# A change to a kernel

A Trainium2 kernel in raw Bass. Each change is traced through the code before it is run; then its result is given, and at the end why.

## The inputs

From the reference program:

~~~python
kernel_name = 'mk_metaformer_d1_conv_nchw512_r2_175e06'
~~~

The reference program's inputs, by name, type and shape:

~~~text
x: float32 [2, 256, 32, 32]
L0_conv_q_w1: float32 [128, 256]
L0_conv_q_g1: float32 [128]
L0_conv_q_b1: float32 [128]
L0_conv_q_w2: float32 [128, 128]
L0_conv_q_g2: float32 [128]
L0_conv_q_b2: float32 [128]
L0_conv_k_w1: float32 [128, 512]
L0_conv_k_g1: float32 [128]
L0_conv_k_b1: float32 [128]
L0_conv_k_w2: float32 [128, 128]
L0_conv_k_g2: float32 [128]
L0_conv_k_b2: float32 [128]
L0_conv_v_w: float32 [128, 512]
L0_conv_v_g: float32 [128]
L0_conv_v_b: float32 [128]
L0_conv_o_w: float32 [256, 128]
L0_conv_o_g: float32 [256]
L0_conv_o_b: float32 [256]
L0_ffn_Wg: float32 [256, 8]
L0_ffn_W1: float32 [8, 256, 1024]
L0_ffn_b1: float32 [8, 1024]
L0_ffn_W2: float32 [8, 1024, 256]
L0_ffn_b2: float32 [8, 256]
~~~

## The kernel

This version passes the check below. Parts that the changes do not touch are left out, as marked.

~~~python
from contextlib import ExitStack
import concourse.bass as bass
from concourse import mybir
F32 = mybir.dt.float32
F32R = mybir.dt.float32r
I32 = mybir.dt.int32
U32 = mybir.dt.uint32
ALU = mybir.AluOpType
ACT = mybir.ActivationFunctionType
AX = mybir.AxisListType
P = 128
B, C, N = 2, 256, 1024
TC = 128
KC = C // P
# ... lines 15 to 19 left out
E, H = 8, 1024
HJ = H // P
MBLK = TOK // P
LEAST = 2
BLOCKS = 2 * TOK // P + LEAST * E
TMAX = BLOCKS // 2
WIDE = 3
TILE = WIDE * P
TILES = TMAX + 3
# ... lines 29 to 31 left out
RING = 4
WCOLS = KC * H + HJ * C
# ... lines 34 to 36 left out
def metaformer_kernel(nc, x_tok_d, q1_d, q2_d, k1_d, k2_d, v_d, o_d, aff_d, og_d, ob_d,
                      wg_d, w1_d, b1_d, w2_d, b2_d, out_d):
    ctx = ExitStack()
    with ctx:
# ... lines 41 to 95 left out
        w_hi = [sb(f"w_hi{i}", [P, WCOLS], F32R, s_w) for i in range(2)]
        w_lo = [sb(f"w_lo{i}", [P, WCOLS], F32R, s_w) for i in range(2)]
# ... lines 98 to 105 left out
        h_raw = [sb(f"h_raw{i}", [P, TILE], stack=s_t) for i in range(RING)]
        h_hi = sb("h_hi", [P, HJ, TILE], F32R, s_t)
        h_lo = sb("h_lo", [P, HJ, TILE], F32R, s_t)
        x_hi = sb("x_hi", [P, KC, TILE], F32R, s_t)
        x_lo = sb("x_lo", [P, KC, TILE], F32R, s_t)
        b2b = sb("b2b", [P, E * C], stack=s_t)
        sb("pad", [P, 4 * TOK + 2 * NBLK * TC + 2 * N - (RING + 2 * HJ + 2 * KC) * TILE - E * C], stack=s_t)
# ... lines 113 to 164 left out
        before = sb("before", [P, 2, E + 1])
# ... lines 166 to 172 left out
        flags = sb("flags", [1, E])
        bounds = sb("bounds", [1, 2, E], I32)
# ... lines 175 to 190 left out
        banks = ctx.enter_context(nc.psum_tensor("banks", [P, 8, 512], F32))
# ... lines 192 to 258 left out
        bounds_ready = sem("bounds_ready")
# ... lines 260 to 271 left out
        l2_done = sem("l2_done")
        y_taken = sem("y_taken")
        y_weighted = sem("y_weighted")
        y_free = sem("y_free")
        scores_kept = sem("scores_kept")
        y_added = sem("y_added")
        gathers_begun = sem("gathers_begun")
        scores_begun = sem("scores_begun")
        scores_moved = sem("scores_moved")
        adds_begun = sem("adds_begun")
        third_done = sem("third_done")
        third_taken = sem("third_taken")
        third_free = sem("third_free")
        third_weighted = sem("third_weighted")
        third_added = sem("third_added")
        idx_third_set = sem("idx_third_set")
        whi_done = sem("whi_done")
        w_split = sem("w_split")
        block = ctx.enter_context(nc.Block())
        PROJ = ([(kind, b + i) for b in (0, 2) for kind in ("q1", "q2") for i in range(2)]
                + [(kind, b + i) for b in (0, 2) for kind, i in
                   (("k1", 0), ("v", 0), ("k1", 1), ("v", 1), ("k2", 0), ("k2", 1))])
        AT = {item: n for n, item in enumerate(PROJ)}
        GROUPS = NBLK // BLKU
        CTX_BANK = [6, 6, 6, 0]
        O_BANK = [7, 7, 7, 7, 1, 2, 3, 1]
        XT_BANK = [7, 7, 7, 5, 6, 7, 0, 5]
        LG_BANK, RANK_BANK, INV_BANK, TABLE_BANK = (4, 3), (2, 1), 6, 7
        TURN_BANK = [4, 6, 4, 6]
        DVE_NORMS = 2
# ... lines 302 to 309 stand in the diff
                         w1_d[e].rearrange("(k p) h -> p k h", p=P)).then_inc(w_loaded[e % 2], 16)
            sp.dma_start(raw[:, KC * H:].rearrange("p (j d) -> p j d", j=HJ),
                         w2_d[e].rearrange("(j p) d -> p j d", p=P)).then_inc(w_loaded[e % 2], 16)
        @block.sync
        def _(sp):
            def load_rows(u):
                sp.dma_start(x1[:, u * BLKU:(u + 1) * BLKU, :],
                             x_tok_d[u * UNIT:(u + 1) * UNIT, :].rearrange("(p j) c -> p j c", j=BLKU)
                             ).then_inc(x_loaded[u], 16)
            load_rows(0)
            load_rows(1)
            sp.dma_start(w_q1[:, :, :], q1_d.rearrange("(k p) o -> p k o", p=P)).then_inc(wq_loaded, 16)
            load_rows(2)
            load_rows(3)
            sp.dma_start(w_q2[:, :], q2_d).then_inc(wq_loaded, 16)
            sp.dma_start(aff[:, :], aff_d).then_inc(wq_loaded, 16)
            for dst, src in ((w_k1, k1_d), (w_v, v_d), (w_g, wg_d)):
                sp.dma_start(dst[:, :, :], src.rearrange("(k p) o -> p k o", p=P)).then_inc(conv_loaded, 16)
            for dst, src in ((w_k2, k2_d), (w_o, o_d),
                             (og, og_d.partition_broadcast(P)), (ob, ob_d.partition_broadcast(P))):
                sp.dma_start(dst[:, :], src).then_inc(conv_loaded, 16)
            sp.dma_start(b1t[:, :], b1_d).then_inc(bias_loaded, 16)
            load_expert(sp, 0)
            sp.wait_ge(pv_ready, GROUPS)
            sp.dma_start(b2b[:, :], b2_d.partition_broadcast(P)).then_inc(bias_loaded, 16)
            def store_rows(half):
                sp.wait_ge(xn2_ready, (4, 12)[half])
                sp.wait_ge(xn2_more, 4)
                sp.wait_ge(scores_ready, half + 1)
# ... lines 339 to 349 left out
            for e in range(2, E):
                sp.wait_ge(w_split, HJ * (e - 1))
# ... lines 352 to 355 left out
        def _(pool):
# ... lines 357 to 385 left out
            def row_norm(u):
                pool.wait_ge(rstd_ready, u + 1)
                for i in range(u * BLKU + DVE_NORMS, (u + 1) * BLKU):
                    pool.tensor_scalar(xn2[:, i, 0:C], x1[:, i, :], mv1[:, i, 0:1], rstd1[:, i:i + 1],
                                       ALU.subtract, ALU.mult).then_inc(normed_more, 1)
# ... lines 391 to 396 left out
            def then(ins):
                steps[0] += 1
                ins.then_inc(newton_step, 1)
                pool.wait_ge(newton_step, steps[0])
            def inverse_std(g):
# ... lines 402 to 404 left out
                for _ in range(3):
                    then(pool.tensor_tensor(rt[:, c], y, rhv[:, c], ALU.mult))
                    then(pool.tensor_tensor(rt[:, c], rt[:, c], y, ALU.mult))
                    then(pool.tensor_scalar(rt[:, c], rt[:, c], 1.5, None, ALU.add))
                    then(pool.tensor_tensor(y, rt[:, c], y, ALU.mult))
                pool.tensor_tensor(nmr[:, c], nmean[:, c], y, ALU.mult).then_inc(nmr_ready, 1)
            def token_norm(g):
                pool.wait_ge(nmr_ready, g + 1)
                for i in range(g * BLKU + 2, (g + 1) * BLKU):
                    pool.tensor_scalar(xn2[:, i, 0:C], x1[:, i, :], rstd_i[:, i:i + 1].bitcast(F32), nmr[:, i:i + 1],
                                       ALU.mult, ALU.add).then_inc(xn2_more, 1)
            def expert_scores(half):
                pool.wait_ge(norm_ready, half + 1)
                then(pool.tensor_tensor(topg[:, :, :], topp[:, :, :].rearrange("p i k -> p k i"),
                                        g2[:, :].unsqueeze(1).broadcast_to([P, 2, HALF]), ALU.mult))
                then(pool.tensor_tensor(scored[:, :, :, :], hot_e[:, :, :, :],
                                        topg[:, :, :].unsqueeze(3).broadcast_to([P, 2, HALF, E]), ALU.mult))
                pool.tensor_tensor(xn2[:, half * HALF:(half + 1) * HALF, C:], scored[:, 0, :, :], scored[:, 1, :, :],
                                   ALU.add).then_inc(scores_ready, 1)
            def row_hots(half):
                pool.wait_ge(rq_ready, half + 1)
                if half:
                    pool.wait_ge(inv_ready, half)
                for i in range(POOL_HOTS):
                    pool.tensor_scalar(hot_r[:, 0, i, :], iota_r[:, :], rf[:, 0, i:i + 1], None, ALU.is_equal
                                       ).then_inc(hot_r_ready, 1)
            for g in range(GROUPS):
                inverse_std(g)
                if g < 2:
                    token_norm(g)
# ... lines 435 to 444 stand in the diff
                                            bass.IndirectOffsetOnAxis(ap=idx_in[:, i:i + 1], axis=0)
                                            ).then_inc(x_gathered, 16)
            def keep_scores(n):
                pool.wait_ge(x_gathered, (n + 1) * (16 * WIDE))
                pool.sem_inc(scores_begun, 1)
                pool.tensor_copy(score_next[:, :, :], xg[:, :, C:]).then_inc(scores_kept, 1)
            def move_scores(n):
                pool.wait_ge(scores_kept, n + 1)
                pool.sem_inc(scores_begun, 1)
# ... lines 454 to 464 stand in the diff
            pool.wait_ge(x1_stored, 16)
            def tile(t, wides):
# ... lines 467 to 472 stand in the diff
                                     ).then_inc(idx_third_set, 1)
                    pool.wait_ge(idx_third_set, wides + 1)
                    pool.sem_inc(third_free, 1)
                pool.wait_ge(xg_turned, t + 2)
                gather(t + 2)
                pool.wait_ge(y_added, t * 32 + 16)
                pool.tensor_copy(idx_out[:, :], row_out[:, bass.ds(t, 1), :].rearrange("p a w -> p (a w)")
                                 ).then_inc(idx_out_set, 1)
                pool.wait_ge(idx_out_set, t + 1)
                pool.sem_inc(y_free, 1)
                if wides is not None:
                    pool.wait_ge(third_weighted, wides + 2)
                    pool.sem_inc(adds_begun, 1)
                    pool.indirect_dma_start(out_d, bass.IndirectOffsetOnAxis(ap=idx_third[:, :], axis=0),
                                            y_out[:, 2, :], None, compute_op=ALU.add).then_inc(third_added, 16)
                pool.wait_ge(y_weighted, t + 2)
                pool.sem_inc(adds_begun, 1)
                for i in range(2):
                    pool.indirect_dma_start(out_d, bass.IndirectOffsetOnAxis(ap=idx_out[:, i:i + 1], axis=0),
# ... lines 492 to 499 stand in the diff
                    tile(t0, None)
                with pool.If(more):
                    with pool.Fori(t0 + 1, t1) as t:
                        tile(t, None)
                t0 = t1
                odd0 = odd1
            pool.wait_ge(y_added, t1 * 32 + 16)
            pool.wait_ge(third_added, odd1 * 16 + 16)
            pool.wait_ge(x_gathered, (t1 + 2) * (16 * WIDE))
        @block.scalar
        def _(act):
            act.wait_ge(consts_made, 13)
            act.activation(warm[:, :], eps_c[:, :], ACT.Sqrt)
            def root(u):
                act.wait_ge(var_ready, BLKU * (u + 1))
                act.activation(rstd1[:, u * BLKU:(u + 1) * BLKU], mv1[:, u * BLKU:(u + 1) * BLKU, 1], ACT.Sqrt,
                               bias=eps_c[:, :]).then_inc(std_ready, 1)
            def channels(u):
                act.wait_ge(xn_turned, u + 1)
                act.activation(x_cn[:, :, u * UNIT:(u + 1) * UNIT], banks[:, TURN_BANK[u]:TURN_BANK[u] + 2, :],
                               ACT.Copy).then_inc(xcn_ready, 1)
            def take(kind, u):
                n = AT[kind, u]
                b = u // 2
                act.wait_ge(proj_ready, n + 1)
                if u >= 2:
                    if kind in ("q1", "k1"):
                        act.wait_ge(proj_ready, AT[kind[0] + "2", u - 2] + 1)
                    elif kind == "v":
# ... lines 529 to 610 left out
            def w_high(k):
# ... lines 612 to 614 left out
                act.activation(w_hi[0][:, c], w_raw[0][:, c], ACT.Copy).then_inc(whi_done, 1)
# ... lines 616 to 667 left out
            def x_high(n):
                act.wait_ge(xg_turned, n + 1)
                if not (isinstance(n, int) and n == 0):
                    act.wait_ge(l1_ready, n * HJ)
                act.activation(x_hi[:, :, :], banks[:, 6:8, 0:TILE], ACT.Copy
                               ).then_inc(xhi_done, 1)
            def tile(t, e, width, split):
                w = width * P
                for j in range(HJ):
                    if j == HJ - 1:
                        x_high(t + 1)
                    act.wait_ge(l1_ready, t * HJ + (j + 1))
                    act.wait_ge(h_split, t * HJ + (j + 1))
                    bias = b1t[:, e * HJ + j:e * HJ + j + 1]
                    act.activation(h_raw[j % RING][:, 0:w], banks[:, j % RING, 0:w], ACT.Gelu, bias=bias)
                    act.wait_ge(l2_done, t * HJ + (j + 1))
                    act.activation(h_hi[:, j, 0:w], banks[:, j % RING, 0:w], ACT.Gelu, bias=bias
                                   ).then_inc(gelu_done, 1)
                    if split and e + 1 < E:
                        if j == 0:
                            act.wait_ge(w_loaded[(e + 1) % 2], 32 * ((e + 1) // 2 + 1))
                            act.wait_ge(l2_done, t * HJ + HJ)
                        c = slice(j * PIECE, (j + 1) * PIECE)
                        act.activation(w_hi[(e + 1) % 2][:, c], w_raw[(e + 1) % 2][:, c], ACT.Copy
                                       ).then_inc(whi_done, 1)
            act.sem_inc(gelu_done, RING)
            act.wait_ge(bounds_ready, 2)
            experts = [expert_bounds(act, e) for e in range(E)]
            t0 = 0
# ... lines 697 to 703 stand in the diff
                    tile(t0, e, 2, True)
                with act.If(more):
                    with act.Fori(t0 + 1, t1) as t:
                        tile(t, e, 2, False)
                t0 = t1
        @block.vector
        def _(dve):
            steps = [0]
            def then(ins):
                steps[0] += 1
                ins.then_inc(dve_step, 1)
                dve.wait_ge(dve_step, steps[0])
            dve.memset(ones[:, :], 1.0).then_inc(ones_made, 1)
            dve.wait_ge(consts_made, 13)
            then(dve.tensor_scalar(k_i[:, 0:1], q_i[:, :], MBLK - 1, None, ALU.bitwise_and))
            then(dve.tensor_scalar(k_i[:, 1:2], k_i[:, 0:1], 1, None, ALU.logical_shift_right))
            then(dve.tensor_copy(k_f[:, :], k_i[:, :]))
            then(dve.tensor_tensor(k_col[:, :], k_f[:, 0:1], k_f[:, 1:2], ALU.add))
            dve.tensor_scalar(k_one[:, :], k_f[:, 0:1], 1.0, None, ALU.add).then_inc(dve_step, 1)
            steps[0] += 1
            then(dve.tensor_scalar(k_move[:, :], k_col[:, :], -1.0, 2.0, ALU.mult, ALU.add))
            def row_stats(u):
                dve.wait_ge(x_loaded[u], 16)
                for i in range(u * BLKU, (u + 1) * BLKU):
                    dve.bn_stats(bst1[:, i, :], x1[:, i, :]).then_inc(dve_step, 1)
                steps[0] += BLKU
                for n, i in enumerate(range(u * BLKU, (u + 1) * BLKU)):
                    dve.wait_ge(dve_step, steps[0] - BLKU + n + 1)
                    dve.bn_aggr(mv1[:, i, :], bst1[:, i, :]).then_inc(var_ready, 1)
            def row_norm(u):
# ... lines 734 to 737 left out
                for i in range(u * BLKU, u * BLKU + DVE_NORMS):
                    dve.tensor_scalar(xn2[:, i, 0:C], x1[:, i, :], mv1[:, i, 0:1], rstd1[:, i:i + 1],
                                      ALU.subtract, ALU.mult).then_inc(normed, 1)
            def global_max(b):
                dve.wait_ge(xcn_ready, 2 * b + 2)
                then(dve.tensor_reduce(gmax[:, b, :], x_cn[:, :, b * N:(b + 1) * N], AX.X, ALU.max))
                dve.tensor_scalar(gmax[:, b, :], gmax[:, b, :], -1.0, None, ALU.mult).then_inc(gmax_ready, 1)
            def global_vector(b):
                dve.wait_ge(gexp_ready, KC * (b + 1))
                for k in range(KC):
                    e = expx[k][:, :]
                    then(dve.scalar_tensor_tensor(e, e, 1.0 / N, x_cn[:, k, b * N:(b + 1) * N],
                                                  ALU.mult, ALU.mult, accum_out=gdot[:, b, k:k + 1]))
                then(dve.reciprocal(gsum[:, b, :], gsum[:, b, :]))
                dve.tensor_tensor(gvec[:, b, :], gdot[:, b, :], gsum[:, b, :], ALU.mult).then_inc(gvec_ready, 1)
            def global_bias(b):
                dve.wait_ge(gproj_ready, b + 1)
                dve.tensor_scalar(kbias[:, b:b + 1], banks[:, 4, 2 * b:2 * b + 1], aff[:, 4:5], aff[:, 5:6],
                                  ALU.mult, ALU.add).then_inc(dve_step, 1)
                dve.tensor_scalar(vbias[:, b:b + 1], banks[:, 4, 2 * b + 1:2 * b + 2], aff[:, 8:9], aff[:, 9:10],
                                  ALU.mult, ALU.add).then_inc(gbias_ready, 1)
# ... lines 759 to 771 left out
            def row_max(r):
                dve.wait_ge(s_ready, r + 1)
                then(dve.tensor_reduce(rmax[:, r:r + 1], banks[:, 2 * (r % 2):2 * (r % 2) + 2, :], AX.XY, ALU.max))
                dve.tensor_scalar(rneg[:, r:r + 1], rmax[:, r:r + 1], -SCALE, None, ALU.mult).then_inc(rmax_ready, 1)
# ... lines 776 to 788 left out
            then(dve.tensor_tensor(w_og[:, :], w_o[:, :], og[:, :], ALU.mult))
# ... lines 790 to 803 left out
            def out_taken(n):
# ... lines 805 to 809 left out
                for i in range(2):
                    k = 2 * n + i
                    ins = dve.scalar_tensor_tensor(o_tmp[:, i, :], banks[:, O_BANK[n], i * C:(i + 1) * C],
                                                   rinv[:, k:k + 1], ob[:, :], ALU.mult, ALU.add)
# ... lines 814 to 818 left out
            def out_rows(n):
                dve.wait_ge(o_taken, n + 1)
                dve.wait_ge(dve_step, steps[0])
                for k in (2 * n, 2 * n + 1):
                    dve.scalar_tensor_tensor(x1[:, k, :], o_tmp[:, k % 2, :], 0.0, x1[:, k, :], ALU.max, ALU.add
# ... lines 824 to 835 left out
            def guess_std(g):
                c = slice(g * BLKU, (g + 1) * BLKU)
                dve.tensor_scalar(nmean[:, c], mv[:, c, 0], -1.0, None, ALU.mult).then_inc(dve_step, 1)
                steps[0] += 1
                then(dve.tensor_scalar(rv[:, c], mv[:, c, 1], TOK_EPS, None, ALU.add))
                dve.tensor_scalar(rhv[:, c], rv[:, c], -0.5, None, ALU.mult).then_inc(dve_step, 1)
                steps[0] += 1
                then(dve.tensor_scalar(ri0[:, c], rv[:, c].bitcast(I32), 1, None, ALU.logical_shift_right))
                dve.tensor_scalar(rstd_i[:, c], ri0[:, c], -1.0, float(0x5F3759DF), ALU.mult, ALU.add
# ... lines 845 to 847 left out
            def route_gates(half):
# ... lines 849 to 869 left out
                dve.tensor_tensor(sel[:, :, :].rearrange("p e i -> p i e"), hot_e[:, 0, :, :], hot_e[:, 1, :, :],
                                  ALU.add).then_inc(sel_ready, 1)
                dve.wait_ge(expd, half + 1)
                then(dve.tensor_reduce(g1[:, :], gate[:, :, 0:E], AX.X, ALU.add))
                then(dve.reciprocal(g1[:, :], g1[:, :]))
                then(dve.tensor_tensor(topp[:, :, :], gate[:, :, E:], g1[:, :].unsqueeze(2).broadcast_to([P, HALF, 2]),
                                       ALU.mult))
                then(dve.scalar_tensor_tensor(g2[:, :], topp[:, :, 0], GATE_EPS, topp[:, :, 1], ALU.add, ALU.add))
                dve.reciprocal(g2[:, :], g2[:, :]).then_inc(norm_ready, 1)
            def route_ranks(half):
# ... lines 880 to 884 left out
                then(dve.tensor_tensor_scan(incl[:, :, :].rearrange("p e i -> p (e i)"),
                                            seg[:, :, :].rearrange("p e i -> p (e i)"), bank[:, E * HALF:],
                                            0.0, ALU.mult, ALU.add))
                then(dve.tensor_tensor(incl[:, :, :], incl[:, :, :], run[half][:, :].unsqueeze(2)
                                       .broadcast_to([P, E, HALF]), ALU.add))
                dve.tensor_copy(run[half + 1][:, :], incl[:, :, HALF - 1]).then_inc(dve_step, 1)
                steps[0] += 1
                dve.tensor_tensor(rank[:, :, :], incl[:, :, :], bank[:, 0:E * HALF].rearrange("p (e i) -> p e i", e=E),
                                  ALU.add).then_inc(rank_taken, 1)
                dve.wait_ge(rank_taken, half + 1)
                then(dve.tensor_tensor(pos3[:, :, :, :], hot_e[:, :, :, :],
                                       rank[:, :, :].rearrange("p e i -> p i e").unsqueeze(1).broadcast_to(spread2),
                                       ALU.mult))
                then(dve.tensor_reduce(posf[:, :, :], pos3[:, :, :, :], AX.X, ALU.add))
# ... lines 899 to 904 left out
                dve.tensor_scalar(r_neg[:, :], rf[:, 1, :], -1.0, None, ALU.mult).then_inc(r_neg_ready, 1)
            def column_hot(half, n):
                k, i = divmod(n, HALF)
                b = half * HALF + i
                dve.tensor_scalar(hot_q[:, k, i, :], iota_r[:, :], qf[:, k, i:i + 1], token_id[:, b:b + 1],
                                  ALU.is_equal, ALU.mult).then_inc(hot_q_ready, 1)
            def hots(half, last):
# ... lines 912 to 917 left out
                for n in range(last):
# ... lines 919 to 949 left out
                out_taken(n)
                out_rows(n)
            for half in range(2):
                route_gates(half)
                route_ranks(half)
                hots(half, (2 * HALF, 6)[half])
            meanwhile(dve.scalar_tensor_tensor(blocks_i[:, 0, :], run[2][:, :], float(P - 1), run[0][:, :],
                                               ALU.add, ALU.subtract), 6)
            meanwhile(dve.tensor_scalar(blocks_i[:, 1, :], blocks_i[:, 0, :], 7, None, ALU.logical_shift_right), 7)
            meanwhile(dve.tensor_scalar(parts_i[:, 2, :], blocks_i[:, 1, :], float(LEAST), None, ALU.max), 8)
            dve.tensor_scalar(parts_i[:, 0, :], parts_i[:, 2, :], 1, None, ALU.logical_shift_right
                              ).then_inc(dve_step, 1)
            steps[0] += 1
            meanwhile(dve.tensor_scalar(parts_i[:, 1, :], parts_i[:, 2, :], 1, None, ALU.bitwise_and), 9)
            meanwhile(dve.tensor_copy(parts[:, :, 1:], parts_i[:, :, :]), 10)
            meanwhile(dve.tensor_tensor_scan(before[:, :, :].rearrange("p a e -> p (a e)"),
                                             seg2[:, :, :].rearrange("p a e -> p (a e)"),
                                             parts[:, 0:2, :].rearrange("p a e -> p (a e)"), 0.0, ALU.mult,
                                             ALU.add), 11)
            dve.scalar_tensor_tensor(scrap[:, 0, :], before[:, 0, 0:E], float(WIDE), own[:, :], ALU.mult, ALU.mult,
                                     accum_out=col_a[:, :]).then_inc(dve_step, 1)
            steps[0] += 1
            meanwhile(dve.tensor_tensor(odd_m[:, :], parts[:, 1, 1:], parts[:, 2, 1:], ALU.mult), 12)
            meanwhile(dve.scalar_tensor_tensor(scrap[:, 1, :], odd_m[:, :], 1.0, own[:, :], ALU.mult, ALU.mult,
                                               accum_out=col_z[:, :]), 13)
            meanwhile(dve.tensor_scalar(col_z[:, :], col_z[:, :], k_one[:, :], k_move[:, :], ALU.is_equal,
                                        ALU.mult), 14)
            meanwhile(dve.tensor_scalar(col_q[:, :], col_z[:, :], col_a[:, :], k_col[:, :], ALU.add, ALU.add), 15)
            dve.tensor_scalar(place[:, :], iota_r[:, 0:SLOTS], col_q[:, :], None, ALU.is_equal
# ... lines 979 to 987 stand in the diff
            then(dve.scalar_tensor_tensor(empty[:, :, :], table, 0.0, spare_row[:, :, :], ALU.is_equal, ALU.mult))
            dve.scalar_tensor_tensor(row_out[:, :, :], table, -1.0, empty[:, :, :], ALU.add, ALU.add
                                     ).then_inc(slots_ready, 1)
            for k in range(HJ):
                c = slice(k * PIECE, (k + 1) * PIECE)
                dve.wait_ge(whi_done, k + 1)
                dve.tensor_tensor(w_lo[0][:, c], w_raw[0][:, c], w_hi[0][:, c].bitcast(F32),
# ... lines 995 to 1001 stand in the diff
                                  ALU.subtract).then_inc(x_split, 1)
            def y_summed(t, e):
                dve.wait_ge(l2_done, t * HJ + 2 * HJ)
                dve.wait_ge(y_weighted, t + 1)
                for i in range(2):
                    ins = dve.tensor_tensor(y_sum[:, i, :], banks[:, 4 + i, 0:C], b2b[:, e * C:(e + 1) * C], ALU.add)
                ins.then_inc(y_taken, 1)
            def y_scaled(t, e):
                dve.wait_ge(y_free, t + 1)
                dve.wait_ge(scores_moved, t + 1)
                dve.wait_ge(y_taken, t + 2)
                for i in range(2):
                    ins = dve.tensor_scalar(y_out[:, i, :], y_sum[:, i, :], score[:, i, e:e + 1], None, ALU.mult)
                ins.then_inc(y_weighted, 1)
            def third(t, e, wides):
                dve.wait_ge(third_done, wides + 1)
                dve.wait_ge(third_weighted, wides + 1)
                dve.tensor_tensor(y_sum[:, 2, :], banks[:, 4, C:2 * C], b2b[:, e * C:(e + 1) * C], ALU.add
                                  ).then_inc(third_taken, 1)
                dve.wait_ge(third_free, wides + 1)
                dve.wait_ge(scores_moved, t + 1)
                dve.wait_ge(third_taken, wides + 1)
                dve.tensor_scalar(y_out[:, 2, :], y_sum[:, 2, :], score[:, 2, e:e + 1], None, ALU.mult
                                  ).then_inc(third_weighted, 1)
            def tile(t, e, before, wides, split):
                w = (2 if wides is None else WIDE) * P
                if before is not None:
                    y_summed(t - 1, before)
                for j in range(HJ):
                    if j == HJ - 1:
                        x_low(t + 1)
                    dve.wait_ge(gelu_done, t * HJ + (j + 1 + RING))
                    dve.wait_ge(l2_done, t * HJ + (j + 1))
                    dve.tensor_tensor(h_lo[:, j, 0:w], h_raw[j % RING][:, 0:w], h_hi[:, j, 0:w].bitcast(F32),
                                      ALU.subtract).then_inc(h_split, 1)
                    if split and e + 1 < E:
                        c = slice(j * PIECE, (j + 1) * PIECE)
                        dve.wait_ge(whi_done, HJ * (e + 1) + j + 1)
                        dve.tensor_tensor(w_lo[(e + 1) % 2][:, c], w_raw[(e + 1) % 2][:, c],
                                          w_hi[(e + 1) % 2][:, c].bitcast(F32), ALU.subtract).then_inc(w_split, 1)
                    if j == 1 and before is not None:
                        y_scaled(t - 1, before)
                if wides is not None:
                    third(t, e, wides)
            dve.sem_inc(h_split, RING)
            dve.sem_inc(third_weighted, 1)
            dve.sem_inc(y_taken, 1)
            dve.sem_inc(y_weighted, 1)
            t0, odd0 = 0, 0
# ... lines 1051 to 1057 stand in the diff
                with dve.Else():
                    tile(t0, e, prior, None, True)
                with dve.If(more):
                    with dve.Fori(t0 + 1, t1) as t:
                        tile(t, e, e, None, False)
                t0 = t1
                odd0 = wides[e]
            y_summed(t0 - 1, E - 1)
            y_scaled(t0 - 1, E - 1)
        @block.tensor
        def _(pe):
            def product3(out, a_hi, a_lo, b_hi, b_lo, start, stop):
                pe.matmul(out, a_hi, b_hi, start=start, stop=False)
                pe.matmul(out, a_hi, b_lo, start=False, stop=False)
                return pe.matmul(out, a_lo, b_hi, start=False, stop=stop)
            pe.wait_ge(ones_made, 1)
            for _ in range(9):
                pe.matmul(banks[:, 7, 0:P], ones[:, :], ones[:, :], start=True, stop=True)
            pe.wait_ge(consts_made, 13)
            def turn_rows(u):
                if u >= 2:
                    pe.wait_ge(xcn_ready, u - 1)
                for j in range(BLKU):
                    if j < DVE_NORMS:
                        pe.wait_ge(normed, DVE_NORMS * u + j + 1)
                    else:
                        pe.wait_ge(normed_more, (BLKU - DVE_NORMS) * u + j - DVE_NORMS + 1)
                    for k in range(KC):
                        ins = pe.transpose(banks[:, TURN_BANK[u] + k, j * P:(j + 1) * P],
                                           xn2[:, u * BLKU + j, k * P:(k + 1) * P], ident[:, :])
# ... lines 1088 to 1151 left out
            def scores(r):
# ... lines 1153 to 1160 left out
                for h in range(2):
                    kc = slice(h * UNIT, (h + 1) * UNIT)
                    ins = product3(banks[:, 2 * (r % 2) + h, :], q_hi[:, qc], q_lo[:, qc], k_hi[:, kc], k_lo[:, kc],
# ... lines 1164 to 1174 left out
            def context(g, quarter):
# ... lines 1176 to 1183 left out
                for m in (2 * quarter, 2 * quarter + 1):
                    ins = product3(banks[:, CTX_BANK[g], :], v_hi[:, m, :], v_lo[:, m, :],
# ... lines 1186 to 1188 left out
            def out_conv(g, pair):
                n = 2 * g + pair
# ... lines 1191 to 1199 left out
                for i in range(2):
                    c = slice((2 * pair + i) * P, (2 * pair + i + 1) * P)
                    ins = product3(banks[:, O_BANK[n], i * C:(i + 1) * C], ctx_hi[:, c], ctx_lo[:, c],
# ... lines 1203 to 1287 left out
            out_conv(3, 0)
            logits(1)
            out_conv(3, 1)
            turn_tokens(2)
            turn_tokens(3)
            logits(2)
            logits(3)
            turn_tokens(4)
            turn_tokens(5)
            logits(4)
            ranks(0)
            logits(5)
            turn_tokens(6)
            turn_tokens(7)
            logits(6)
            logits(7)
            inverse(0, 0)
            ranks(1)
            inverse(0, 1)
            inverse(1, 0)
            inverse(1, 1)
            pe.wait_ge(inv_taken, 1)
            pe.wait_ge(place_ready, 1)
            pe.matmul(banks[:, TABLE_BANK, 0:SLOTS], slot_t[:, :], place[:, :], start=True, stop=True
                      ).then_inc(table_ready, 1)
            def turn_x(n):
                pe.wait_ge(x_gathered, (n + 1) * (16 * WIDE))
                for i in range(WIDE):
                    for k in range(KC):
# ... lines 1317 to 1331 stand in the diff
                c = slice(KC * H + j * C, KC * H + (j + 1) * C)
# ... lines 1333 to 1399 stand in the diff
    from concourse.bass_utils import run_bass_kernel_spmd
    a = {k.replace("L0_conv_", "").replace("L0_ffn_", ""): np.asarray(v) for k, v in inputs.items()}
    x = a["x"]
    shape = x.shape
    cn = np.ascontiguousarray(x.reshape(B, C, N))
    tok = np.ascontiguousarray(cn.transpose(0, 2, 1).reshape(TOK, C))
    aff = np.stack([a[n] for n in ("q_g1", "q_b1", "q_g2", "q_b2", "k_g1", "k_b1", "k_g2", "k_b2", "v_g", "v_b")],
                   axis=1)
    arrays = dict(
        x_tok=tok, q1=a["q_w1"].T, q2=a["q_w2"].T, k1=a["k_w1"].T, k2=a["k_w2"].T, v=a["v_w"].T,
        o=a["o_w"].T, aff=aff, og=a["o_g"], ob=a["o_b"], wg=a["Wg"], w1=a["W1"],
        b1=a["b1"].reshape(E, HJ, P).transpose(2, 0, 1).reshape(P, E * HJ), w2=a["W2"],
        b2=a["b2"].reshape(E * C))
    arrays = {f"in_{k}": np.ascontiguousarray(v) for k, v in arrays.items()}
    nc = bacc.Bacc("TRN2", target_bir_lowering=False, num_devices=1)
    args = [nc.dram_tensor(k, v.shape, mybir.dt.from_np(v.dtype), kind="ExternalInput").ap()
            for k, v in arrays.items()]
    out = nc.dram_tensor("out_rows", (TOK + TILE, C), F32, kind="ExternalOutput").ap()
    metaformer_kernel(nc, *args, out)
    rows = run_bass_kernel_spmd(nc, [arrays], core_ids=[0]).results[0]["out_rows"][:TOK]
    return np.ascontiguousarray(rows.reshape(B, N, C).transpose(0, 2, 1)).reshape(shape)
~~~

## The check

Each version is built for the chip and then run in the instruction-level simulator with its race detector on. The run must end, and the outputs must be finite and agree with the reference within bounds. A version can fail by a data race, a semaphore race, a deadlock, NaN or inf, wrong values, a read of memory that it has not written, or a refusal by the build. The simulator fills memory that was never written with NaN and refuses most reads of bytes that still belong to an earlier tile.

## Change 1, to the kernel above

~~~diff
--- before.py
+++ after.py
@@ -302,8 +302,11 @@
         POOL_HOTS = 6
         O_STEP = [9, 10, 14, 15]
         def expert_bounds(eng, e):
-            word = eng.value_load(bounds[0:1, 0, e:e + 1], min_val=4, max_val=4 * TMAX + 3)
-            return word // 4, word % 4 // 2, word % 2
+            word = eng.value_load(bounds[0:1, 0, bass.ds(e, 1)], min_val=4, max_val=132 * TMAX + 3)
+            why = "VectorE counts at most TMAX tiles"
+            first = nc.s_assert_within(word // 128, 0, TMAX - 1, skip_runtime_bounds_check_because=why)
+            after = nc.s_assert_within(word % 128 // 4, 1, TMAX, skip_runtime_bounds_check_because=why)
+            return first, after, word % 4 // 2, word % 2
         def load_expert(sp, e):
             raw = w_raw[e % 2]
             sp.dma_start(raw[:, 0:KC * H].rearrange("p (k h) -> p k h", k=KC),
@@ -435,10 +438,11 @@
             for half in range(2):
                 expert_scores(half)
                 row_hots(half)
-            def gather(n):
+            def gather_index(n):
                 pool.tensor_copy(idx_in[:, :], row_in[:, bass.ds(n, 1), :].rearrange("p a w -> p (a w)")
                                  ).then_inc(idx_in_set, 1)
                 pool.wait_ge(idx_in_set, n + 1)
+            def gather(n):
                 pool.sem_inc(gathers_begun, 1)
                 for i in range(WIDE):
                     pool.indirect_dma_start(xg[:, i, :], None, xs_d,
@@ -454,11 +458,13 @@
                 pool.tensor_copy(score[:, :, :], score_next[:, :, :]).then_inc(scores_moved, 1)
             pool.wait_ge(slots_ready, 1)
             pool.wait_ge(xs_stored, 32)
+            gather_index(0)
             gather(0)
             pool.wait_ge(bounds_ready, 2)
             t0, odd0 = 0, 0
             keep_scores(0)
             move_scores(0)
+            gather_index(1)
             pool.wait_ge(xg_turned, 1)
             gather(1)
             pool.wait_ge(slots_ready, 2)
@@ -467,6 +473,7 @@
                 pool.wait_ge(scores_moved, t + 1)
                 keep_scores(t + 1)
                 pool.wait_ge(scores_kept, t + 2)
+                gather_index(t + 2)
                 if wides is not None:
                     pool.wait_ge(third_added, wides * 16 + 16)
                     pool.tensor_copy(idx_third[:, :], row_out[:, bass.ds(t, 1), 2:3].rearrange("p a w -> p (a w)")
@@ -492,8 +499,8 @@
                                             y_out[:, i, :], None, compute_op=ALU.add).then_inc(y_added, 16)
                 move_scores(t + 1)
             for e in range(E):
-                t1, odd, more = expert_bounds(pool, e)
-                odd1 = pool.value_load(bounds[0:1, 1, e:e + 1], min_val=0, max_val=E)
+                _, t1, odd, more = expert_bounds(pool, e)
+                odd1 = pool.value_load(bounds[0:1, 1, e:e + 1], min_val=0, max_val=17 * E) % 16
                 with pool.If(odd):
                     tile(t0, odd0)
                 with pool.Else():
@@ -697,7 +704,7 @@
             x_high(0)
             act.wait_ge(bias_loaded, 32)
             for e in range(E):
-                t1, odd, more = experts[e]
+                _, t1, odd, more = experts[e]
                 with act.If(odd):
                     tile(t0, e, WIDE, True)
                 with act.Else():
@@ -979,9 +986,11 @@
                               ).then_inc(place_ready, 1)
             then(dve.tensor_scalar(many[:, :], parts[0:1, 0, 1:], 1.0, None, ALU.is_gt))
             then(dve.scalar_tensor_tensor(flags[:, :], parts[0:1, 1, 1:], 2.0, many[:, :], ALU.mult, ALU.add))
-            dve.scalar_tensor_tensor(bounds[:, 0, :], before[0:1, 0, 1:], 4.0, flags[:, :], ALU.mult, ALU.add
+            then(dve.scalar_tensor_tensor(flags[:, :], before[0:1, 0, 1:], 4.0, flags[:, :], ALU.mult, ALU.add))
+            dve.scalar_tensor_tensor(bounds[:, 0, :], before[0:1, 0, 0:E], 128.0, flags[:, :], ALU.mult, ALU.add
                                      ).then_inc(bounds_ready, 1)
-            dve.tensor_copy(bounds[:, 1, :], before[0:1, 1, 1:]).then_inc(bounds_ready, 1)
+            dve.scalar_tensor_tensor(bounds[:, 1, :], before[0:1, 1, 0:E], 16.0, before[0:1, 1, 1:], ALU.mult, ALU.add
+                                     ).then_inc(bounds_ready, 1)
             dve.wait_ge(table_ready, 1)
             table = banks[:, TABLE_BANK, 0:SLOTS].rearrange("p (t w) -> p t w", w=WIDE)
             dve.tensor_scalar(row_in[:, :, :], table, -1.0, 0.0, ALU.add, ALU.max).then_inc(slots_ready, 1)
@@ -995,7 +1004,7 @@
                                   ALU.subtract).then_inc(w_split, 1)
             dve.wait_ge(bounds_ready, 2)
             experts = [expert_bounds(dve, e) for e in range(E)]
-            wides = [dve.value_load(bounds[0:1, 1, e:e + 1], min_val=0, max_val=E) for e in range(E)]
+            wides = [dve.value_load(bounds[0:1, 1, e:e + 1], min_val=0, max_val=17 * E) % 16 for e in range(E)]
             def x_low(n):
                 dve.wait_ge(xhi_done, n + 1)
                 dve.tensor_tensor(x_lo[:, :, :], banks[:, 6:8, 0:TILE], x_hi[:, :, :].bitcast(F32),
@@ -1051,7 +1060,7 @@
             x_low(0)
             dve.wait_ge(bias_loaded, 32)
             for e in range(E):
-                t1, odd, more = experts[e]
+                _, t1, odd, more = experts[e]
                 prior = e - 1 if e else None
                 with dve.If(odd):
                     tile(t0, e, prior, odd0, True)
@@ -1317,15 +1326,15 @@
                         ins = pe.transpose(banks[:, 6 + k, i * P:(i + 1) * P], xg[:, i, k * P:(k + 1) * P],
                                            ident[:, :])
                 ins.then_inc(xg_turned, 1)
-            def layer1(t, e, j, width):
+            def layer1(t, odd, j, width):
                 pe.wait_ge(gelu_done, t * HJ + (j + 1))
                 w = width * P
                 for k in range(KC):
                     c = slice(k * H + j * P, k * H + (j + 1) * P)
-                    ins = product3(banks[:, j % RING, 0:w], w_hi[e % 2][:, c], w_lo[e % 2][:, c], x_hi[:, k, 0:w],
+                    ins = product3(banks[:, j % RING, 0:w], w_hi[odd][:, c], w_lo[odd][:, c], x_hi[:, k, 0:w],
                                    x_lo[:, k, 0:w], k == 0, k == KC - 1)
                 ins.then_inc(l1_ready, 1)
-            def layer2(t, e, j, blocks):
+            def layer2(t, odd, j, blocks):
                 pe.wait_ge(h_split, t * HJ + (j + 1 + RING))
                 if j == 0:
                     pe.wait_ge(y_taken, t + 1)
@@ -1333,67 +1342,69 @@
                 for i in blocks:
                     r = slice(i * P, (i + 1) * P)
                     out = banks[:, 4 + i % 2, i // 2 * C:(i // 2 + 1) * C]
-                    pe.matmul(out, h_hi[:, j, r], w_hi[e % 2][:, c], start=j == 0 and i < 2, stop=False,
+                    pe.matmul(out, h_hi[:, j, r], w_hi[odd][:, c], start=j == 0 and i < 2, stop=False,
                               skip_group_check=True)
-                    pe.matmul(out, h_hi[:, j, r], w_lo[e % 2][:, c], start=False, stop=False,
+                    pe.matmul(out, h_hi[:, j, r], w_lo[odd][:, c], start=False, stop=False,
                               skip_group_check=True)
-                    ins = pe.matmul(out, h_lo[:, j, r], w_hi[e % 2][:, c], start=False, stop=j == HJ - 1,
+                    ins = pe.matmul(out, h_lo[:, j, r], w_hi[odd][:, c], start=False, stop=j == HJ - 1,
                                     skip_group_check=True)
                 if blocks == (2,) and j == HJ - 1:
                     ins.then_inc(third_done, 1)
                 elif 0 in blocks:
                     ins.then_inc(l2_done, 1)
-            def tile(t, e, wides, before):
+            def tile(t, e, odd, wides, new, pair):
                 width = 2 if wides is None else WIDE
-                new = before != e
+                before = 1 - odd if new else odd
                 pe.wait_ge(x_split, t + 1)
                 if new:
                     pe.wait_ge(w_split, HJ * e + HJ // 2)
-                layer1(t, e, 0, width)
-                if before is not None:
+                layer1(t, odd, 0, width)
+                if new and odd == 0:
+                    with pe.If(pair):
+                        layer2(t - 1, before, HJ - 1, (0, 1))
+                else:
                     layer2(t - 1, before, HJ - 1, (0, 1))
                 for j in range(1, RING):
-                    layer1(t, e, j, width)
+                    layer1(t, odd, j, width)
                 if new:
-                    pe.wait_ge(w_split, HJ * (e + 1))
+                    pe.wait_ge(w_split, HJ * e + HJ)
                 for j in range(RING, HJ):
                     if j == HJ - 1:
                         turn_x(t + 1)
-                    layer1(t, e, j, width)
-                    layer2(t, e, j - RING, tuple(range(width)))
+                    layer1(t, odd, j, width)
+                    layer2(t, odd, j - RING, tuple(range(width)))
                 for j in range(HJ - RING, HJ - 2):
-                    layer2(t, e, j, tuple(range(width)))
+                    layer2(t, odd, j, tuple(range(width)))
                 if wides is None:
-                    layer2(t, e, HJ - 2, (0, 1))
+                    layer2(t, odd, HJ - 2, (0, 1))
                 else:
-                    layer2(t, e, HJ - 2, (2,))
-                    layer2(t, e, HJ - 1, (2,))
-                    layer2(t, e, HJ - 2, (1,))
+                    layer2(t, odd, HJ - 2, (2,))
+                    layer2(t, odd, HJ - 1, (2,))
+                    layer2(t, odd, HJ - 2, (1,))
                     pe.wait_ge(third_taken, wides + 1)
-                    layer2(t, e, HJ - 2, (0,))
+                    layer2(t, odd, HJ - 2, (0,))
             pe.sem_inc(l2_done, HJ)
             pe.wait_ge(slots_ready, 2)
             for _ in range(10):
                 pe.matmul(banks[:, 0, 0:P], ones[:, :], ones[:, :], start=True, stop=True)
             pe.wait_ge(bounds_ready, 2)
-            t0, odd0 = 0, 0
             turn_x(0)
             for _ in range(8):
                 pe.matmul(banks[:, 0, 0:P], ones[:, :], ones[:, :], start=True, stop=True)
-            for e in range(E):
-                t1, odd, more = expert_bounds(pe, e)
-                odd1 = pe.value_load(bounds[0:1, 1, e:e + 1], min_val=0, max_val=E)
-                before = e - 1 if e else None
-                with pe.If(odd):
-                    tile(t0, e, odd0, before)
-                with pe.Else():
-                    tile(t0, e, None, before)
-                with pe.If(more):
-                    with pe.Fori(t0 + 1, t1) as t:
-                        tile(t, e, None, e)
-                t0 = t1
-                odd0 = odd1
-            layer2(t0 - 1, E - 1, HJ - 1, (0, 1))
+            with pe.Fori(0, E // 2) as pair:
+                for n in range(2):
+                    e = pair * 2 + n
+                    t0, t1, odd, more = expert_bounds(pe, e)
+                    wides = pe.value_load(bounds[0:1, 1, bass.ds(e, 1)], min_val=0, max_val=17 * E)
+                    with pe.If(odd):
+                        tile(t0, e, n, wides // 16, True, pair)
+                    with pe.Else():
+                        tile(t0, e, n, None, True, pair)
+                    with pe.If(more):
+                        with pe.Fori(t0 + 1, t1) as t:
+                            tile(t, e, n, None, False, pair)
+            last = expert_bounds(pe, E - 1)[1]
+            layer2(last - 1, 1, HJ - 1, (0, 1))
 def kernel(**inputs):
     import numpy as np
     import concourse.bacc as bacc
~~~

### Trace

1. Hunks in order.
   - `expert_bounds` reads `bounds[0:1, 0, bass.ds(e, 1)]` and decodes four values.
   - Pool: the copy into `idx_in` leaves `gather` for `gather_index(n)`, called before the `xg_turned` wait. Touches `idx_in`, `idx_in_set`.
   - Pool's `odd1` takes `% 16`; ACT unpacks four values.
   - VectorE packs `bounds[:, 0, :]` as start*128 + end*4 + flags and `bounds[:, 1, :]` as 16*previous + after. It reads columns 0:E of `before`.
   - VectorE's `wides` takes `% 16`, and it unpacks four values.
   - TensorE: `layer1`/`layer2`/`tile` take a static parity, the expert loop becomes `pe.Fori(0, E // 2)` with two experts a trip, and the carried `layer2` sits under `pe.If(pair)` where parity is 0.

2. Does the packed word decode without overlap? TOK is B*N = 2048 on the input shape, so BLOCKS = 32 + 16 = 48 and TMAX = 24. The low part is at most 4*24 + 3 = 99, under 128. With start 0, end 3, odd 1, more 1 the word is 15: 15//128 = 0, 15%128//4 = 3, 15%4//2 = 1, 15%2 = 1. With start 20 and end 24 and both flags it is 2560 + 99 = 2659, giving 20, 24, 1, 1. The declared maximum 132*24 + 3 = 3171 covers it, and the minimum is 0 + 4*1 = 4. All are exact in fp32.

3. Does the second word overlap? Both counts are at most 8, so 16*8 + 8 = 136 = 17*E, and `% 16` returns the after count. A middle case of previous 3, after 4 is 52: 52//16 = 3, 52%16 = 4. This matches the old `odd0` and `odd1`.

4. Who writes column 0 of `before`? `before` has E+1 columns per row, and the scan writes all 2*(E+1). Row 0's column 0 was already read as each expert's start, in `scrap[:, 0, :]` through `before[:, 0, 0:E]`. Row 1's column 0 is a new read. It equals zero if `seg2` resets there and `parts` column 0 is zero; both fills are in omitted lines. The printed scan carries state across the rows, so odd counts starting from zero at column 1 require a reset, and the extra column has use only as that leading zero. Nothing printed contradicts zero, and the bytes are certainly written.

5. Are the VectorE additions ordered? The first `flags` write is under `then`, which waits for `dve_step`. The new in-place `flags` op, `before*4 + flags`, is also under `then`, so the bounds op reads the finished value. The in-place op uses identical element addresses. `before` finished under `meanwhile(..., 11)`; that helper's body is omitted, yet the old code read `before` from the same point. `many` is likewise complete. Two `bounds_ready` increments remain, so each `wait_ge(bounds_ready, 2)` still covers both rows. Inputs all start at partition 0. The extra `dve_step` is counted in `steps[0]`.

6. Can `gather_index` overwrite `idx_in` while an earlier gather reads it? `gather_index(1)` follows `keep_scores(0)`, whose `wait_ge(x_gathered, 48)` needs all three gathers of 16. In `tile(t)`, `gather_index(t + 2)` follows `keep_scores(t + 1)`, waiting `(t + 2) * 48`. For t = 0 that is 96, the total of gathers 0 and 1; for t = 23 it is 1200, covering 0 through 24. The last reader has completed, and the Trainium skill's DMA page says a full increment means the data has landed. New indices reach the next DMA after `wait_ge(idx_in_set, n + 1)`: 1, 2, then t + 3. The index t + 2 is at most 25 within TILES = 27.

7. Is `xg` still protected? `gather(1)` follows `wait_ge(xg_turned, 1)` and `move_scores(0)`'s wait on `scores_kept` 1. `gather(t + 2)` follows `wait_ge(scores_kept, t + 2)` and `xg_turned` t + 2. No wait was removed. The moved copy depends only on completed gathers and `row_in`, ready at `slots_ready` 1, so it adds no cycle.

8. Does the TensorE loop select the right weights? Trip pair 0, n 0: e = 0, slot 0, new. Since odd == 0, the carried layer is guarded by `pe.If(pair)` and skipped, as `before is None` did. n = 1: e = 1, slot 1, `before` = 0, and the carried layer 7 of tile t0 - 1 runs unguarded on slot 0. Pair 2, n 0: e = 4, slot 0, `before` = 1, guard true. Last: e = 7, slot 1, `before` = 0. Tiles inside the inner `Fori` have new False and `before` = odd. The tail uses expert 7's end and slot 1, equal to the old `(E - 1) % 2`.

9. Do the waits keep their values? `w_split` is awaited at 8e + 4 then 8e + 8; e = 0 gives 4, 8, and e = 7 gives 60, 64, the last being HJ*E increments. `third_taken` uses `wides // 16` + 1, matching VectorE's `odd0`. `l2_done`, `l1_ready` and `third_done` increments are unchanged. If t0 = 0, the skipped branch's expression is (0 - 1)*8 + 12 = 4, so the awaited value is not negative. The intermediate -1 occurs only under the false branch.

10. Could accumulation or WAR on weights shift? `start=j == 0 and i < 2` is untouched, and product order is the same. ACT overwrites the other slot only after `l2_done` reaches t*HJ + HJ, which TensorE meets after the carried layer of tile t - 1: 8 initial plus 8t. For t = 0 the initial 8 suffice and nothing carried exists.

11. Are dynamic reads bounded? `pair` spans 0..3, so e spans 0..7 inside E = 8. The assertions narrow first to 0..23 and after to 1..24, the latter restoring the old range for `bass.ds(t, 1)`. Register demand on ACT and VectorE for the extra decoded values cannot be totalled from the printed lines. The keyword and the dynamic `value_load` are builder matters that no printed line refuses.

12. Forecast: no ordering, count or encoding fault follows from the printed lines. The riskiest new access is the early overwrite of `idx_in`, closed by `pool.wait_ge(x_gathered, (n + 1) * (16 * WIDE))`. What remains is small: the unseen zero in row 1 of `before` and the builder's acceptance of the asserted dynamic values. A pass is expected.

Verdict before the run: it passes the check (chance of passing: 85 in 100).

### Result

The version passed the check. It also gave the right result on a Trainium2 chip.

## Why change 1 passed

A near version read memory that it had not written, or went out of bounds:

~~~text
RuntimeError: Attempt to read data for sbuf tensor h_hi (id: 84) accessed memory that's potentially conflicting with
  - q_hi1 (line 42, 
~~~

From that version to this one:

~~~diff
--- before.py
+++ after.py
@@ -1353,5 +1353,5 @@
                 elif 0 in blocks:
                     ins.then_inc(l2_done, 1)
-            def tile(t, e, odd, wides, new):
+            def tile(t, e, odd, wides, new, pair):
                 width = 2 if wides is None else WIDE
                 before = 1 - odd if new else odd
@@ -1360,5 +1360,9 @@
                     pe.wait_ge(w_split, HJ * e + HJ // 2)
                 layer1(t, odd, 0, width)
-                layer2(t - 1, before, HJ - 1, (0, 1))
+                if new and odd == 0:
+                    with pe.If(pair):
+                        layer2(t - 1, before, HJ - 1, (0, 1))
+                else:
+                    layer2(t - 1, before, HJ - 1, (0, 1))
                 for j in range(1, RING):
                     layer1(t, odd, j, width)
@@ -1380,5 +1384,5 @@
                     pe.wait_ge(third_taken, wides + 1)
                     layer2(t, odd, HJ - 2, (0,))
-            pe.sem_inc(l2_done, HJ - 1)
+            pe.sem_inc(l2_done, HJ)
             pe.wait_ge(slots_ready, 2)
             for _ in range(10):
@@ -1394,10 +1398,10 @@
                     wides = pe.value_load(bounds[0:1, 1, bass.ds(e, 1)], min_val=0, max_val=17 * E)
                     with pe.If(odd):
-                        tile(t0, e, n, wides // 16, True)
+                        tile(t0, e, n, wides // 16, True, pair)
                     with pe.Else():
-                        tile(t0, e, n, None, True)
+                        tile(t0, e, n, None, True, pair)
                     with pe.If(more):
                         with pe.Fori(t0 + 1, t1) as t:
-                            tile(t, e, n, None, False)
+                            tile(t, e, n, None, False, pair)
             last = expert_bounds(pe, E - 1)[1]
             layer2(last - 1, 1, HJ - 1, (0, 1))
~~~

The place most easily broken is the carried `layer2(t - 1, before, HJ - 1, (0, 1))` of the very first tile. With `t` = 0 its wait is `h_split` ≥ (0 − 1)·8 + 7 + 1 + 4 = 4, which `dve.sem_inc(h_split, RING)` meets before any hidden block is split. The wait therefore orders nothing. It would read `h_hi[:, 7, r]` and `h_lo[:, 7, r]` before ACT and VectorE write them for tile 0. The line that keeps it right is `with pe.If(pair):` under `if new and odd == 0:`. At pair 0 the call is skipped; for experts 2, 4 and 6 it runs, and for odd experts it runs unguarded, each time after an earlier tile exists.

The near version ran the call unconditionally and started `l2_done` at `HJ - 1`, letting that extra call supply the eighth increment. The message names a read of `h_hi` conflicting with `q_hi1`: bytes last held by another tensor. It prints no instruction, but the only differing lines that read `h_hi` are this call, and the repair removes it only at pair 0. With the call skipped, `pe.sem_inc(l2_done, HJ)` restores the 8. The deciding rule, that most reads of bytes still holding another tensor's data are refused, comes from the check's description and the checker's message.

The trace in hindsight. The forecast was right. Step 8 decided it: at pair 0 "the carried layer is guarded by `pe.If(pair)` and skipped". Step 9 computed the wait value 4 but did not add that `sem_inc(h_split, RING)` already meets it, so the stale `h_hi` read that only the guard prevents was never named; step 12 ranked `idx_in` as riskiest instead, where the `x_gathered` totals of 96 and 1200 do hold. Step 4 rested on left-out fills of `seg2` and `parts`, step 5 on the unseen body of `meanwhile`, and step 11 on builder behaviour. The pass settles, for the inputs run, the decoded odd counts, and the builder's acceptance of the dynamic loads and asserted ranges.

To carry over. When a software-pipelined loop is rolled up, check the first trip's carried stage: if its wait is already met by a starting credit, that wait does not keep it from reading unwritten buffers (here the guard does), and the credit of the semaphore it increments must match whether it runs.
